# A change to a kernel

A Trainium2 kernel in raw Bass. Each change is traced through the code before it is run; then its result is given, and at the end why.

## The inputs

From the reference program:

~~~python
kernel_name = 'mk_macaron_d2_jaxref_r8_5182d2'
~~~

The reference program's inputs, by name, type and shape:

~~~text
L0_attn_hidden_states: float32 [2, 1024, 256]
L0_attn_Wq: float32 [256, 256]
L0_attn_Wk: float32 [256, 256]
L0_attn_Wv: float32 [256, 256]
L0_attn_Wo: float32 [256, 256]
L0_ffn_proj1: float32 [1024, 256]
L0_ffn_proj1_bias: float32 [1024]
L0_ffn_proj2: float32 [256, 1024]
L0_ffn_proj2_bias: float32 [256]
L0_ffn_gate_w: float32 [256, 8]
L1_attn_Wq: float32 [2048, 256]
L1_attn_Wk: float32 [512, 256]
L1_attn_Wv: float32 [512, 256]
L1_attn_Wo: float32 [256, 2048]
L1_attn_bo: float32 [256]
L1_ffn_W1: float32 [6, 1024, 256]
L1_ffn_B1: float32 [6, 1024]
L1_ffn_W2: float32 [6, 256, 1024]
L1_ffn_B2: float32 [6, 256]
L1_ffn_LN_G: float32 [5, 256]
L1_ffn_LN_B: float32 [5, 256]
~~~

## The kernel

This version passes the check below. Parts that the changes do not touch are left out, as marked.

~~~python
from contextlib import ExitStack
import concourse.bass as bass
import numpy as np
from concourse import mybir
from concourse.alu_op_type import AluOpType as ALU
PART = 128
BATCH, SEQ, DIM = 2, 1024, 256
TOKENS = BATCH * SEQ
HIDDEN = 1024
BLOCKS = 6
CHUNK = 512
CHUNKS = TOKENS // CHUNK
TILES = TOKENS // PART
TPC = CHUNK // PART
KD = DIM // PART
# ... lines 16 to 21 left out
GROUP = 4
GROUPS = BATCH * HEADS // GROUP
QT = SEQ // PART
# ... lines 25 to 46 left out
def build(nc, a):
# ... lines 48 to 51 left out
    with ctx:
        def sb(name, shape, dt=f32, stack=ctx):
            return stack.enter_context(nc.sbuf_tensor(name, shape, dt))
        def sem(name):
            return ctx.enter_context(nc.semaphore(name))
# ... lines 57 to 61 left out
        xTf = sb("xTf", [PART, KD, CHUNK])
# ... lines 63 to 128 left out
        ps = ctx.enter_context(nc.psum_tensor("ps", [PART, 8, CHUNK], f32))
# ... lines 130 to 183 left out
        exp_done = sem("exp_done")
# ... lines 185 to 192 left out
        misc_high = sem("misc_high")
        misc_free = sem("misc_free")
# ... lines 195 to 203 left out
        def phase(k):
            p = Phase()
            p.k, p.blocks, p.l1 = k, FFN_BLOCKS[k], FFN_BLOCKS[k] > 1
            p.g0, p.n0 = CHUNKS * sum(FFN_BLOCKS[:k]), sum(FFN_BLOCKS[:k])
            p.pre = k in PRE
            p.s0 = p.g0 + CHUNKS * sum(j in PRE for j in range(k + 1))
            p.entries = sum(j in PRE for j in range(k + 1))
            p.norms0 = p.s0 - (CHUNKS - 1) * p.entries
            if k == 3:
                p.s0, p.norms0 = p.s0 - EARLY, p.norms0 + 1
            p.tab = 1 if p.l1 else 0
            p.xb0 = CHUNKS * BLOCKS if k == 3 else 0
            p.last = "final" if k == 3 else "last"
            return p
        def walk(p, engine, step):
            def at(blk, c, par, kind):
                return p.g0 + CHUNKS * blk + c, p.s0 + CHUNKS * blk + c, c, blk, par, kind
            def block_steps(blk, par, kind, before):
# ... lines 222 to 227 stand in the diff
                        step(at(blk, c, par, kind), at(blk, c - 1, par, kind))
                    return
                with engine.Fori(1, CHUNKS) as c:
                    step(at(blk, c, par, kind), at(blk, c - 1, par, kind))
            par0, last = p.n0 % 2, p.blocks - 1
            block_steps(0, par0, p.last if last == 0 else "inner", None)
            if p.blocks > 1:
                with engine.Fori(0, (p.blocks - 2) // 2) as i:
# ... lines 236 to 241 stand in the diff
            return (p.g0 + CHUNKS * p.blocks - 1, p.s0 + CHUNKS * p.blocks - 1, CHUNKS - 1,
                    p.blocks - 1, (p.n0 + p.blocks - 1) % 2, p.last)
        def positive(v):
            return not isinstance(v, int) or v > 0
        def wait(e, semaphore, v):
            if positive(v):
                e.wait_ge(semaphore, v)
        def wait_apart(e, *waits):
            for _, v in waits:
                if not isinstance(v, int):
                    e.compute_val(v)
            e.wait_ge(in_loaded, 16 * N_IN)
            for semaphore, v in waits:
                wait(e, semaphore, v)
        def pe_transpose_chunk(pe, s):
            pe.wait_ge(xn_ready, s + 1)
            wait(pe, aff_done, s)
            for k in range(KD):
                for t in range(TPC):
                    last = nc.tensor.transpose(ps[:, TPS + k, t * PART:(t + 1) * PART],
                                               xn[:, t, k * PART:(k + 1) * PART], ident[:])
            last.then_inc(tr_ready, 1)
        def pe_step(pe, p, at, prev):
            g, s, c, blk, par, kind = at
# ... lines 266 to 268 left out
            else:
                pe.wait_ge(w_split, 4 * (p.n0 + blk + 1))
            pe.wait_ge(xT_ready, s - CHUNKS + 1)
            def mm1(j):
                wait(pe, gelu_done, HT * g + j + 1 - 4)
# ... lines 274 to 283 left out
            for j in range(HT):
# ... lines 285 to 289 left out
                elif prev is not None:
                    pe_second(pe, prev, HT - LAG + j)
                if opening and c == 1 and j == LAG:
                    pe_transpose_chunk(pe, p.s0 - 1)
            if opening and c == 0:
                pe_transpose_chunk(pe, p.s0 - 2)
            if prev is not None and prev[5] != "final":
                pe_transpose_chunk(pe, prev[1])
        def pe_second(pe, at, j):
            g, s, c, blk, par, kind = at
            pe.wait_ge(low_done, HT * g + j + 1)
            for t in range(TPC):
                if j == 0 and t % 2 == 0:
                    wait(pe, y_free, 2 * g - 1 + t // 2)
                for n, (hp, wp) in enumerate(PARTS):
                    last = nc.tensor.matmul(
                        y_ps[:, t, :], hid[:, hp, j % 4, t * PART:(t + 1) * PART],
                        w[par][:, wp, 1, j * DIM:(j + 1) * DIM],
                        start=j == 0 and n == 0 and t % 2 == 0, stop=j == HT - 1 and n == 2,
                        skip_group_check=True)
                if j == HT - 1 and t == 1:
# ... lines 311 to 322 stand in the diff
            for k in range(KD):
                last = nc.scalar.activation(xTf[:, k, :], ps[:, TPS + k, :], ACT.Identity,
                                            bias=bT[:, bass.ds(row * KD + k, 1)],
                                            scale=gT[:, bass.ds(row * KD + k, 1)])
            last.then_inc(aff_done, 1)
            wait_apart(act, (aff_done, s + 1))
            nc.scalar.activation(xT[:, 0, :, bass.ds(c * CHUNK, CHUNK)], xTf[:], ACT.Copy)\
                .then_inc(xTh_done, 1)
        def act_step(act, p, at, prev):
            g, s, c, blk, par, kind = at
            def gelu(j):
                wait_apart(act, (hid_ready, HT * g + j + 1),
                           (low_done, HT * g + j + 1 - 4))
                nc.scalar.activation(gel[:, j % 4, :], ps[:, HPS + j % 4, :], ACT.Gelu,
                                     bias=b1[:, bass.ds((p.tab + blk) * HT + j, 1)]).then_inc(gelu_done, 1)
            def high(j):
                act.wait_ge(gelu_done, HT * g + j + 1)
                wait(act, mm2_done, HT * g + j + 1 - 4)
                nc.scalar.activation(hid[:, 0, j % 4, :], gel[:, j % 4, :], ACT.Copy).then_inc(round_done, 1)
            for j in range(HT + 1):
# ... lines 343 to 346 left out
                if j == 3 and splits_next(p, kind):
                    act_split(act, p, at)
                if p.k == 0 and prev is None and 4 <= j < 8:
# ... lines 350 to 355 left out
        def dve_take(dve, p, at):
            g, s, c, blk, par, kind = at
            tiles = bass.ds(c * TPC, TPC)
            if p.l1:
                dve.wait_ge(xb_ready, p.xb0 + CHUNKS * blk + c + 1)
            for bank in range(2):
                two = slice(2 * bank, 2 * bank + 2)
                if p.l1:
                    add = xb[:, bass.ds(c * TPC + 2 * bank, 2), :]
                else:
                    add = rows[:, B2_0:B2_0 + 1, :].broadcast_to([PART, 2, DIM])
                if bank == 0:
                    dve.wait_ge(y_half, g + 1)
                else:
                    dve.wait_ge(mm2_done, HT * g + HT)
                nc.vector.tensor_tensor(rb[:, two, :], y_ps[:, two, :], add, ALU.add).then_inc(y_free, 1)
            dve.wait_ge(y_free, 2 * g + 2)
            if kind != "inner":
                nc.vector.scalar_tensor_tensor(x[:, tiles, :], rb[:], 0.5, x[:, tiles, :], ALU.mult, ALU.add)\
                    .then_inc(x_updated, 1)
                wait_apart(dve, (x_updated, CHUNKS * p.k + c + 1))
        def dve_norm(dve, s, c, inner, xb_made, before, chunks=1, early=False):
            n = [0]
            def link(ins):
                n[0] += 1
                ins.then_inc(dve_link, 1)
                links = before * NORM_LINKS
                if n[0] == 1:
                    wait_apart(dve, (dve_link, links + 1))
                else:
                    dve.wait_ge(dve_link, links + n[0])
            tiles = TPC * chunks
            def src(t):
                return rb[:, t, :] if inner else x[:, bass.ds(c * TPC + t, 1), :]
            def statistics():
                for t in range(tiles):
                    last = nc.vector.bn_stats(stats[:, t, :], src(t))
                link(last)
            def variance():
                for t in range(tiles):
                    last = nc.vector.bn_aggr(mv[:, t, :], stats[:, t, :])
                link(last)
                link(nc.vector.tensor_scalar(var[:, 0:tiles], mv[:, 0:tiles, 1], EPS, None, ALU.add))
                link(nc.vector.tensor_scalar(nt[:, 0:tiles].bitcast(i32), var[:, 0:tiles].bitcast(i32), 1, None,
                                             ALU.logical_shift_right))
                link(nc.vector.tensor_scalar(rstd[:, 0:tiles].bitcast(i32), nt[:, 0:tiles].bitcast(i32), -1.0,
                                             float(RSQRT_GUESS), ALU.mult, ALU.add))
            def newton():
                link(nc.vector.tensor_tensor(nt[:, 0:tiles], rstd[:, 0:tiles], rstd[:, 0:tiles], ALU.mult))
                link(nc.vector.scalar_tensor_tensor(nt[:, 0:tiles], nt[:, 0:tiles], -0.5, var[:, 0:tiles],
                                                    ALU.mult, ALU.mult))
                link(nc.vector.scalar_tensor_tensor(rstd[:, 0:tiles], nt[:, 0:tiles], 1.5, rstd[:, 0:tiles],
                                                    ALU.add, ALU.mult))
            def apply(chunk):
                assert n[0] == NORM_LINKS
                if not early:
                    wait(dve, tr_ready, s + chunk)
                elif chunk:
                    dve.wait_ge(misc_ready, uses(GROUPS - 1, "n", chunk, 2 * chunk - 1) + 1)
                if not isinstance(xb_made, int) or xb_made > 0:
                    wait(dve, xb_ready, xb_made + chunk)
                for t in range(TPC):
                    at = chunk * TPC + t
                    last = nc.vector.tensor_scalar(xn[:, t, :], src(at), mv[:, at, 0:1], rstd[:, at:at + 1],
                                                   ALU.subtract, ALU.mult)
                last.then_inc(xn_early if early else xn_ready, 1)
            return [statistics, variance, newton, newton, newton] + [lambda k=k: apply(k) for k in range(chunks)]
        def dve_low_input(dve, s, c):
            dve.wait_ge(xTh_done, s + 1)
            chunk = bass.ds(c * CHUNK, CHUNK)
            nc.vector.tensor_tensor(xT[:, 1, :, chunk], xTf[:], xT[:, 0, :, chunk].bitcast(f32),
                                    ALU.subtract).then_inc(xT_ready, 1)
        def dve_step(dve, p, at, prev):
            g, s, c, blk, par, kind = at
            def low(j):
                dve.wait_ge(round_done, HT * g + j + 1)
                nc.vector.tensor_tensor(hid[:, 1, j % 4, :], gel[:, j % 4, :],
                                        hid[:, 0, j % 4, :].bitcast(f32), ALU.subtract).then_inc(low_done, 1)
            parts, late, opening = [], [], first_block(p, at)
            if opening and c < 2:
                if c == 0:
# ... lines 437 to 444 stand in the diff
                    late.pop(0)()
                if opening and (c, j) == (1, 5):
                    dve_low_input(dve, p.s0 - 1, EARLY + 1)
                if p.k == 0 and prev is None and 5 <= j < 8:
                    dve_split_a0(dve, j - 5)
                    if j == 7:
                        dve_split_a0(dve, 3)
# ... lines 452 to 458 stand in the diff
                    parts = parts[2 if j >= 4 else 1:]
            assert not parts and not late
            if opening and c == 0:
                dve_low_input(dve, p.s0 - 2, EARLY)
            if prev is not None and prev[5] != "final":
                dve_low_input(dve, prev[1], prev[2])
        late_norm = []
        def dve_late_norm(dve, p):
            return dve_norm(dve, p.s0 - EARLY, EARLY, False, CHUNKS * BLOCKS + EARLY, p.norms0 - 1, EARLY)
        def dve_early_norm(dve, p):
            return dve_norm(dve, 0, 0, False, CHUNKS * BLOCKS, p.norms0 - 2, EARLY, True)
        def dve_entry(dve, p):
            if not p.pre or p.k == 3:
                return
            s = p.s0 - CHUNKS
            parts = dve_norm(dve, s, 0, False, 0, p.norms0 - 1, CHUNKS)
            for part in parts[:-CHUNKS]:
                part()
            for c in range(CHUNKS + 1):
                if c < CHUNKS:
                    parts[c - CHUNKS]()
# ... lines 480 to 493 stand in the diff
            nc.gpsimd.tensor_tensor(xb[:, bass.ds(c * TPC, TPC), :], xn[:], rows[:, B2_1:B2_1 + 1, :]
                                    .broadcast_to([PART, TPC, DIM]), ALU.add).then_inc(xb_ready, 1)
        def pool_xb(pool, s, c, blk, scaled):
            wait_apart(pool, (xn_ready, s + 1))
# ... lines 498 to 500 left out
            if blk is None:
                pool_residual(pool, c)
            else:
                nc.gpsimd.tensor_tensor(xb[:, tiles, :], xn[:], row(GAIN + blk), ALU.mult)\
                    .then_inc(xb_scaled, 1)
                wait_apart(pool, (xb_scaled, scaled + 1))
                nc.gpsimd.tensor_tensor(xb[:, tiles, :], xb[:, tiles, :], row(B2_1 + 1 + blk), ALU.add)\
# ... lines 508 to 512 left out
        def entry_high(act, p, quarters=range(4)):
            act.wait_ge(w_loaded, 16 * (p.n0 + 1))
            for q in quarters:
                nc.scalar.activation(quarter(w[p.n0 % 2][:, 0], q), quarter(entry_raw(p), q), ACT.Copy)\
                    .then_inc(w_high, 1)
        def entry_low(e, engine, p, quarters):
            for q in quarters:
                e.wait_ge(w_high, 4 * p.n0 + q + 1)
                engine.tensor_tensor(quarter(w[p.n0 % 2][:, 1], q), quarter(entry_raw(p), q),
                                     quarter(w[p.n0 % 2][:, 0], q).bitcast(f32), ALU.subtract).then_inc(w_split, 1)
        w_flat = [[w[p][:, part, :, :].rearrange("p h n -> p (h n)") for part in range(2)] for p in range(2)]
        wraw_flat = wraw[:, :, :].rearrange("p h n -> p (h n)")
        def splits_next(p, kind):
            return kind == "inner" or p.k == 1
        def act_split(act, p, at):
            g, s, c, blk, par, kind = at
            n, cols = p.n0 + blk + 1, bass.ds(c * HIDDEN, HIDDEN)
            wait_apart(act, (w_loaded, 16 * (n + 1)), (mm2_done, (n - 1) * (HT * CHUNKS)))
            nc.scalar.activation(w_flat[1 - par][0][:, cols], wraw_flat[:, cols], ACT.Copy).then_inc(w_high, 1)
        def dve_split(dve, p, at):
            g, s, c, blk, par, kind = at
            n, cols = p.n0 + blk + 1, bass.ds(c * HIDDEN, HIDDEN)
            wait_apart(dve, (w_high, 4 * n + c + 1))
            nc.vector.tensor_tensor(w_flat[1 - par][1][:, cols], wraw_flat[:, cols],
                                    w_flat[1 - par][0][:, cols].bitcast(f32), ALU.subtract).then_inc(w_split, 1)
        def pool_post(pool, p, at):
            g, s, c, blk, par, kind = at
            if p.k == 1:
                pool_xb(pool, s, c, None, None)
            elif p.l1 and kind == "inner":
                pool_xb(pool, s, c, blk, CHUNKS * blk + c + (CHUNKS * (BLOCKS - 1) if p.k == 3 else 0))
# ... lines 544 to 550 stand in the diff
                return 0
            if p.k == 1:
                return c
            if p.k == 2:
                return CHUNKS + CHUNKS * blk + c if kind == "inner" else CHUNKS * BLOCKS
            return CHUNKS * BLOCKS + CHUNKS + CHUNKS * blk + c
        S_PS, AV_PS, MISC_PS = 0, 6, 7
        T_BANKS = (4, 5)
        ORDER = dict(
            pe=("s6 wo3- s7 k0' m0 t2 t3 k1' v0' v1' q0' m1 m2 m3 t4 t5 q1' m4 t6 t7 m5 "
               "s0' s1' wo0 t8 m6 t9 wo1 t10 m7 s2' t11 w0' s3' m8 m9 m10 m11 s4' w1' "
# ... lines 562 to 595 left out
        def uses(i1, item, h, n):
            group = i1 + h // GROUP
            return A1_MISC * group + USES[which_group(group)][item, h % GROUP, n]
# ... lines 599 to 603 left out
        def p_rows(qt):
            whole, at = (p_lo, P_AT(qt)) if qt < 4 else (p_hi, P_AT(qt) - P_AT(4))
            return whole[:, at:at + (qt + 1) * PART]
        BANK_USED = {0: -1, 1: -1, 2: 0, 3: 0, 4: 2, 5: 4, 6: 5, 7: 6}
        def key_tile(m):
            qc, kt = (0, m) if m < 4 else (1, m - 4)
# ... lines 610 to 629 left out
        def opening_items(e, engine):
            p, at = phase(2), tail(phase(2))
            g, s, c = at[:3]
            if engine == "pe":
                def turned():
                    e.wait_ge(misc_free, uses(0, "w", 0, 1) + 1)
                    pe_transpose_chunk(e, s)
# ... lines 637 to 642 left out
            if engine == "act":
                return {("exp", 0, 6): [lambda: act_affine(e, s, c, 0)]}
            norm = dve_norm(e, s, c, False, xb_before(p, at), s - p.s0 + p.norms0)
            return {("v", 0, 0): [lambda: dve_take(e, p, at)], ("v", 0, 1): norm[:1], ("q", 0, 1): norm[1:2],
                    ("max", 0, 0): norm[2:3], ("max", 0, 1): norm[3:4], ("max", 0, 2): norm[4:5],
                    ("max", 0, 3): norm[5:], ("max", 0, 7): [lambda: dve_low_input(e, s, c)]}
        def closing_items(e, engine):
            p = phase(3)
            if engine == "act":
                return {("high", 3, 10): lambda: entry_high(e, p, (0, 1))}
            if engine == "dve":
                norm = dve_early_norm(e, p)
                def begin():
                    e.wait_ge(misc_free, A1_MISC * (GROUPS - 2))
                    norm[0]()
# ... lines 658 to 663 stand in the diff
            at = {"k": 0, "v": 1, "q": 2 + h, "o": 6 + h}[which] * DIM
            if which == "o":
                return w_o1[:, part, h * DIM:(h + 1) * DIM]
            return w_kvq[:, part, at + k * HD1:at + (k + 1) * HD1]
        A1_PIECE = {"k": 0, "v": 1, "q": 2, "o": 6}
        def pe_att(pe, i1):
            i, b, g = group_of(i1)
            def scores(h, qt):
                u, width = GROUP * i + h, (qt + 1) * PART
                wait(pe, exp_done, QT * u + BANK_USED[qt])
                if qt == 0:
                    pe.wait_ge(misc_free, uses(i1, "q", h, 1) + 1)
                base = score_banks(qt)[0]
                for bank in range((width + CHUNK - 1) // CHUNK):
                    n = min(CHUNK, width - bank * CHUNK)
                    dst = ps[:, base + bank, 0:n]
                    q, k = slice(qt * PART, (qt + 1) * PART), slice(bank * CHUNK, bank * CHUNK + n)
                    diagonal = bank == qt // 4
                    for x3, (qp, kp) in enumerate(PARTS):
                        last = nc.tensor.matmul(dst, q_sb[:, h % 2, qp, q], k_sb[:, kp, k],
                                                start=x3 == 0, stop=x3 == 2 and not diagonal)
                    if diagonal:
                        last = nc.tensor.matmul(ps[:, base + bank, n - PART:n], ident_b[:], mask_b[:],
                                                start=False, stop=True)
                last.then_inc(s_ready, 1)
            def transpose(h, m):
                u, (qc, kt, q0) = GROUP * i + h, key_tile(m)
                if kt == 0:
                    pe.wait_ge(exp_done, QT * u + 4 * qc + 4)
                wait(pe, pt_low, 12 * u + m - 1)
                for qi in range(q0, TPC):
                    last = nc.tensor.transpose(ps[:, T_BANKS[m % 2], qi * PART:(qi + 1) * PART],
                                               p_rows(4 * qc + qi)[:, kt * PART:(kt + 1) * PART], ident[:])
                last.then_inc(pt_ready, 1)
            def product(h, m):
                u, (qc, kt, q0) = GROUP * i + h, key_tile(m)
                if h == 0 and m in (0, 8):
                    pe.wait_ge(misc_free, uses(i1, "w", 0, m // 8) + 1)
                pe.wait_ge(pt_low, 12 * u + m + 1)
                if kt == 0:
                    wait(pe, ctx_low, 2 * u + qc)
                cols = slice(q0 * PART, CHUNK)
                for n, (vp, pp) in enumerate(PARTS):
                    last = nc.tensor.matmul(ps[:, AV_PS, cols], v_sb[:, vp, kt, :], pT[:, pp, m % PT_SLOTS, cols],
                                            start=kt == 0 and n == 0, stop=kt == 3 + 4 * qc and n == 2)
                last.then_inc(av_done, 1)
# ... lines 710 to 720 stand in the diff
                last.then_inc(misc_ready, 1)
            def transpose_early(h, n):
                c, k = n // KD, n % KD
                pe.wait_ge(xn_early, c + 1)
                wait(pe, misc_free, uses(i1, "n", h, n))
                for t in range(TPC):
                    last = nc.tensor.transpose(ps[:, MISC_PS, t * PART:(t + 1) * PART],
                                               xn[:, t, k * PART:(k + 1) * PART], ident[:])
                last.then_inc(misc_ready, 1)
            def transpose_values(h, r):
                wait(pe, misc_free, uses(i1, "w", h, r))
                for t in range(TPC):
                    last = nc.tensor.transpose(ps[:, MISC_PS, t * PART:(t + 1) * PART],
                                               xTf[:, r, t * PART:(t + 1) * PART], ident[:])
                last.then_inc(misc_ready, 1)
            def out_tiles(t0, weight, done):
                for t in range(2):
                    for n, (cp, wp) in enumerate(PARTS):
                        last = nc.tensor.matmul(ps[:, MISC_PS, t * DIM:(t + 1) * DIM],
                                                ctxT[:, cp, (t0 + t) * PART:(t0 + t + 1) * PART], weight(wp),
                                                start=t == 0 and n == 0, stop=n == 2, skip_group_check=True)
                last.then_inc(done, 1)
            def head_output(h, r):
                pe.wait_ge(ctx_low, 2 * (GROUP * i + h) + r // 2 + 1)
                pe.wait_ge(misc_free, uses(i1, "wo", h, r))
                pe.wait_ge(w1_split, 10 * i1 + 6 + h + 1)
                out_tiles(2 * r, lambda wp: a1_piece(wp, "o", h), misc_ready)
# ... lines 748 to 750 left out
        def act_att(act, i1):
            i, b, g = group_of(i1)
            def exp(h, qt):
                u = GROUP * i + h
                act.wait_ge(max_ready, QT * u + qt + 1)
                wait(act, pt_ready, 12 * (u - 1) + (12 if qt >= 4 else 4))
                nc.scalar.activation(p_rows(qt), score_view(qt), ACT.Exp,
                                     bias=negmax[:, h % 2, qt:qt + 1],
                                     accum_out=rowsum[:, h % 2, qt:qt + 1]).then_inc(exp_done, 1)
            def high(h, m):
                u, q0 = GROUP * i + h, key_tile(m)[2]
                act.wait_ge(pt_ready, 12 * u + m + 1)
                wait(act, av_done, 12 * u + m + 1 - PT_SLOTS)
                nc.scalar.activation(pT[:, 0, m % PT_SLOTS, q0 * PART:],
                                     ps[:, T_BANKS[m % 2], q0 * PART:],
                                     ACT.Copy).then_inc(pt_high, 1)
            def ctx_part(h, qc):
                u, cols = GROUP * i + h, slice(qc * CHUNK, (qc + 1) * CHUNK)
                act.wait_ge(av_done, 12 * u + 4 + 8 * qc)
                wait(act, misc_ready, uses(i1, "wo", h - 1, 2 * qc + 1) + 1)
                nc.scalar.activation(ctxT[:, 0, cols], ps[:, AV_PS, :], ACT.Copy).then_inc(ctx_high, 1)
            def projected(which, h, half):
                act.wait_ge(misc_ready, uses(i1, which, h, half) + 1)
                if which == "w":
                    wait(act, av_done, 12 * GROUP * i - 4 * (1 - half))
                    dst = v_sb[:, 0, 4 * half:4 * half + 4, :].rearrange("p t n -> p (t n)")
# ... lines 777 to 783 stand in the diff
                nc.scalar.activation(xT[:, 0, k, c * CHUNK:(c + 1) * CHUNK], ps[:, MISC_PS, :], ACT.Copy)\
                    .then_inc(misc_high, 1)
            return dict(exp=exp, high=high, c=ctx_part, n=early,
                        q=lambda h, half: projected("q", h, half), k=lambda h, half: projected("k", h, half),
                        w=lambda h, half: projected("w", h, half))
        def dve_att(dve, i1):
            i, b, g = group_of(i1)
            def maximum(h, qt):
                dve.wait_ge(s_ready, QT * (GROUP * i + h) + qt + 1)
                nc.vector.tensor_reduce(negmax[:, h % 2, qt:qt + 1], score_view(qt), AX.X, ALU.max,
                                        negate=True).then_inc(max_ready, 1)
            def inverse(h, qt):
                dve.wait_ge(exp_done, QT * (GROUP * i + h) + qt + 1)
                nc.vector.reciprocal(rowinv[:, h % 2, qt:qt + 1], rowsum[:, h % 2, qt:qt + 1])\
                    .then_inc(inv_ready, 1)
            def low(h, m):
                q0 = key_tile(m)[2]
                dve.wait_ge(pt_high, 12 * (GROUP * i + h) + m + 1)
                nc.vector.tensor_tensor(pT[:, 1, m % PT_SLOTS, q0 * PART:],
                                        ps[:, T_BANKS[m % 2], q0 * PART:],
                                        pT[:, 0, m % PT_SLOTS, q0 * PART:].bitcast(f32),
                                        ALU.subtract).then_inc(pt_low, 1)
            def ctx_part(h, qc):
                u, cols = GROUP * i + h, slice(qc * CHUNK, (qc + 1) * CHUNK)
                dve.wait_ge(ctx_high, 2 * u + qc + 1)
                nc.vector.tensor_tensor(ctxT[:, 1, cols], ps[:, AV_PS, :],
                                        ctxT[:, 0, cols].bitcast(f32), ALU.subtract).then_inc(ctx_low, 1)
            def projected(which, h, half):
                dve.wait_ge(misc_high, A1_HIGHS * i1 + HIGHS[which_group(i1)][which, h, half] + 1)
# ... lines 813 to 823 stand in the diff
                if h == 0 and r == 0:
                    dve.wait_ge(bo_added, CHUNKS)
                for t in range(2):
                    dst = x[:, bass.ds(b * QT + 2 * r + t, 1), :].rearrange("p o e -> p (o e)")
                    last = nc.vector.scalar_tensor_tensor(dst, ps[:, MISC_PS, t * DIM:(t + 1) * DIM],
                                                          rowinv[:, h % 2, 2 * r + t:2 * r + t + 1], dst,
                                                          ALU.mult, ALU.add)
                last.then_inc(misc_free, 1)
            def early(h, n):
                c, k = n // KD, n % KD
                cols = slice(c * CHUNK, (c + 1) * CHUNK)
                dve.wait_ge(misc_high, A1_HIGHS * i1 + HIGHS[which_group(i1)]["n", h, n] + 1)
                nc.vector.tensor_tensor(xT[:, 1, k, cols], ps[:, MISC_PS, :], xT[:, 0, k, cols].bitcast(f32),
                                        ALU.subtract).then_inc(misc_free, 1)
# ... lines 838 to 840 left out
        def last_use(piece):
            return max(n + 1 for uses_ in USES for (which, h, _), n in uses_.items()
                       if which not in "wn" and piece == A1_PIECE["o" if which == "wo" else which] + h)
        a1_raw = wraw_flat.rearrange("p (n e) -> p n e", e=DIM)
        def pool_split_a1(pool, i, first, pieces=range(10)):
            wait_apart(pool, (w1_loaded, 16 * (i + 1)))
            for piece in pieces:
# ... lines 848 to 853 left out
                nc.gpsimd.tensor_tensor(tile[:, 1, cols], a1_raw[:, piece, :], tile[:, 0, cols].bitcast(f32),
                                        ALU.subtract).then_inc(w1_split, 1)
# ... lines 856 to 869 left out
        def act_split_a0(act, piece):
            act.wait_ge(a_loaded, 16)
            tile, to, of = a0_split(piece)
            nc.scalar.activation(tile[:, 0, to], xb_flat[:, of], ACT.Copy).then_inc(a_high, 1)
        def dve_split_a0(dve, piece):
            tile, to, of = a0_split(piece)
# ... lines 876 to 878 left out
        def pool_rope_a0(pool):
            def low_part(n):
                pool.wait_ge(rope_high, n + 1)
                nc.gpsimd.tensor_tensor(rope_hl[:, 1, n % 2, :], rope[:, 2, n % 2, :],
                                        rope_hl[:, 0, n % 2, :].bitcast(f32), ALU.subtract).then_inc(rope_low, 1)
# ... lines 884 to 886 left out
            for n in range(N_PIECES):
# ... lines 888 to 901 left out
                if n == V_FROM + 4:
                    pool.wait_ge(proj_ready, 16)
                    pool.wait_ge(v_ready, QT // 2)
# ... lines 905 to 908 left out
        def sp_project_a0(sp, load):
# ... lines 910 to 920 left out
            def load_maxima(g):
                sp.wait_ge(ring_free, RING.index(("N", g)) + 1)
                for h in range(GROUP):
                    for part in range(2):
                        row = h % 2 * HROW + STACK + part
                        sp.dma_start(QK[g % 3][0][row:row + 1, h // 2, :].rearrange("o (t n) -> o t n", n=PART)
                                     .bitcast(f32),
                                     nmT[h * QT:(h + 1) * QT, g % 2, part, :].bitcast(f32))\
# ... lines 929 to 944 left out
            for g in range(GROUPS):
                load_maxima(g)
                if g == 0:
                    sp.wait_ge(k_ones, 3)
                    load_heads(2)
# ... lines 950 to 957 stand in the diff
        AV0_PS = 6
        def plan_a0():
            todo, last_t = [], T_GROUP * GROUPS
            def rows_of(j):
# ... lines 962 to 990 left out
            def rows_beside(i, half):
# ... lines 992 to 994 left out
                elif j == last_t + 1:
                    todo.append(("N", GROUPS - 1))
            for i in range(steps + AV_LAG):
                if i < steps:
                    todo += [("T", i // len(TILE_STEPS), i % len(TILE_STEPS), p) for p in range(2)]
                rows_beside(i, 0)
                if i >= AV_LAG:
# ... lines 1002 to 1008 stand in the diff
                            b = g // GROUP
                            for n in range(4):
                                late.setdefault(i + 2 + n // 2, []).append(("E", b, n // 2, n % 2))
                                late.setdefault(i + 4 + n // 2, []).append(("O", b, n))
# ... lines 1013 to 1025 left out
        def tile_step(s):
            qc, kt = TILE_STEPS[s]
            q0 = max(0, kt - 4 * qc) * PART
            return qc, kt, q0, CHUNK - q0, kt >= 4 * qc
        def row_step(u):
            qt, kc = ROW_STEPS[u]
            return qt, kc, min(CHUNK, (qt + 1) * PART - kc * CHUNK), kc == qt // 4
        def ring_bank(item):
            n = RING.index(item)
            return n, ps[:, RING_PS[n % 3], :]
        def pe_attend_a0(pe):
            def ring(item):
                n, bank = ring_bank(item)
                wait(pe, ring_free, n - 2)
# ... lines 1040 to 1063 left out
            def values(m):
# ... lines 1065 to 1067 left out
                wait(pe, v_taken, m)
# ... lines 1069 to 1078 left out
            def rows(g, u, p):
# ... lines 1080 to 1084 left out
                dst = [ring(("U", g, u, p, a)) for a in range(2)]
# ... lines 1086 to 1096 left out
            def tiles(g, s, p):
                qc, kt, q0, width, diagonal = tile_step(s)
# ... lines 1099 to 1103 left out
                wait(pe, t_exp, i - 1)
                dst = [ps[:, 2 * p + a, 0:width] for a in range(2)]
                for a in range(2):
                    stack = slice(a * HROW, a * HROW + STACK + 2)
                    last = nc.tensor.matmul(dst[a], QK[g % 3][1][stack, p, kt * PART:(kt + 1) * PART],
                                            QK[g % 3][0][stack, p, qc * CHUNK + q0:(qc + 1) * CHUNK],
                                            start=True, stop=not diagonal)
                for part in range(2 if diagonal else 0):
                    for a in range(2):
                        last = causal(a, dst[a], 1, part)
                last.then_inc(t_ready, 1)
            def weighted(g, s):
                qc, kt, q0, width, _ = tile_step(s)
                step = len(TILE_STEPS) * g + s
# ... lines 1118 to 1121 left out
                if kt == 0:
                    wait(pe, ctx_taken, 2 * g + qc)
                for h in range(GROUP):
                    mine = slice(32 * h, 32 * h + 32)
                    at = (g % GROUP * GROUP + h) * VW
# ... lines 1127 to 1133 stand in the diff
                pe.wait_ge(max_joined, g + 1)
                nc.tensor.transpose(dst[:, 0:PART], nmx[:, g % 2, :], ident[:]).then_inc(ring_ready, 1)
            def turn_context(g, qc):
                dst = ring(("C", g, qc))
                pe.wait_ge(ctx_taken, 2 * g + qc + 1)
                for t in range(TPC):
                    last = nc.tensor.transpose(dst[:, t * PART:(t + 1) * PART],
                                               ctx_raw[:, qc, t * PART:(t + 1) * PART], ident[:])
                last.then_inc(ring_ready, 1)
            def turn_back(b, k, half):
                dst = ring(("E", b, k, half))
                pe.wait_ge(ring_free, RING.index(("C", GROUP * b + GROUP - 1, 1)) + 1)
                for t in range(TPC):
                    last = nc.tensor.transpose(dst[:, t * PART:(t + 1) * PART],
                                               ctx_n[:, TPC * half + t, k * PART:(k + 1) * PART], ident[:])
                last.then_inc(ring_ready, 1)
            def output(b, r):
                dst = ring(("O", b, r))
# ... lines 1152 to 1154 left out
                for t in range(2):
                    tok = slice((2 * r + t) * PART, (2 * r + t + 1) * PART)
                    for cp, wp in PARTS:
                        for k in range(KD):
                            last = nc.tensor.matmul(dst[:, t * DIM:(t + 1) * DIM], ctxT0[:, cp, k, tok],
                                                    w_o[:, wp, k * DIM:(k + 1) * DIM], start=first,
                                                    stop=(cp, wp) == (0, 0) and k == KD - 1, skip_group_check=True)
                            first = False
                last.then_inc(ring_ready, 1)
            run_a0(dict(S=second_tail, P=piece, V=values, G=lambda: pe_transpose_chunk(pe, tail(phase(0))[1]),
                        U=rows, T=tiles, A=weighted, N=turn_maxima, C=turn_context, E=turn_back, O=output))
        def act_attend_a0(act):
            def tiles(g, s, p):
# ... lines 1168 to 1170 left out
                wait(act, av0_done, step - P_STEPS + 1)
                nc.scalar.activation(PT0[step % P_STEPS][:, 2 * p:2 * p + 2, 0:width],
                                     ps[:, 2 * p:2 * p + 2, 0:width], ACT.Exp).then_inc(t_exp, 1)
            def take_context(g, qc):
                act.wait_ge(av0_done, len(TILE_STEPS) * g + 8 * qc + 4)
                if g:
                    act.wait_ge(ring_ready, RING.index(("C", g - 1, qc)) + 1)
                nc.scalar.activation(ctx_raw[:, qc, :], ps[:, AV0_PS, :], ACT.Copy).then_inc(ctx_taken, 1)
            def high_maxima(g):
                n, src = ring_bank(("N", g))
# ... lines 1181 to 1183 left out
                nc.scalar.activation(nmT[:, g % 2, 0, :], src[0:GROUP * QT, 0:PART], ACT.Copy).then_inc(ring_high, 1)
            def high_context(b, k, half):
                n, src = ring_bank(("E", b, k, half))
# ... lines 1187 to 1191 left out
            def values(m):
                act.wait_ge(v_ready, m + 1)
                nc.scalar.activation(
                    v_f[:, 2 * m:2 * m + 2, 0:HEADS * VW].rearrange("p t (h d) -> p t h d", h=HEADS)[:, :, :, 0:HD0],
                    ps[:, AV0_PS, :].rearrange("p (t h d) -> p t h d", t=2, h=HEADS), ACT.Copy).then_inc(v_taken, 1)
# ... lines 1197 to 1207 left out
        def dve_attend_a0(dve):
            def rows(g, u, p):
# ... lines 1210 to 1212 left out
                for a in range(2):
                    n, src = ring_bank(("U", g, u, p, a))
# ... lines 1215 to 1218 left out
            def join_maxima(g):
                dve.wait_ge(ring_free, RING.index(("U", g, len(ROW_STEPS) - 1, 1, 1)) + 1)
# ... lines 1221 to 1223 left out
            def low_maxima(g):
                _, src = ring_bank(("N", g))
                dve.wait_ge(ring_high, BY_BOTH.index(("N", g)) + 1)
                nc.vector.tensor_tensor(nmT[:, g % 2, 1, :], src[0:GROUP * QT, 0:PART],
                                        nmT[:, g % 2, 0, :].bitcast(f32), ALU.subtract).then_inc(ring_free, 1)
            def normalise(g, qc):
                n, src = ring_bank(("C", g, qc))
                src = src.rearrange("p (t h d) -> p t h d", t=TPC, h=GROUP)
# ... lines 1232 to 1243 left out
            def low_context(b, k, half):
                _, src = ring_bank(("E", b, k, half))
# ... lines 1246 to 1249 left out
            def output(b, r):
                n, src = ring_bank(("O", b, r))
                dst = x[:, b * QT + 2 * r:b * QT + 2 * r + 2, :]
# ... lines 1253 to 1343 left out
        def _(pool):
# ... lines 1345 to 1354 left out
            for k in range(PHASES):
                p = phase(k)
                if k == 1:
                    pool_rope_a0(pool)
                if k == 3:
                    pool.wait_ge(mm2_done, HT * (p.g0 - CHUNKS))
                    pool_split_a1(pool, 0, True, range(6))
                    pool.wait_ge(mm2_done, HT * p.g0)
# ... lines 1363 to 1373 left out
                        pool.wait_ge(xn_early, c + 1)
                        pool_residual(pool, c)
                if p.pre:
                    entry_low(pool, nc.gpsimd, p, range(4))
                if k == 3:
# ... lines 1379 to 1385 stand in the diff
            act.wait_ge(tab_ready, 1)
            for k in range(PHASES):
                p = phase(k)
                if k == 1:
                    act_attend_a0(act)
                if k == 3:
                    attention(act, "act", act_att)
                    act.wait_ge(av_done, 12 * GROUP * GROUPS)
                    entry_high(act, p, (2, 3))
                if p.pre and k != 3:
                    x_ready(act, k)
# ... lines 1397 to 1404 stand in the diff
            for k in range(PHASES):
                p = phase(k)
                if k == 1:
                    dve_attend_a0(dve)
                if k == 3:
# ... lines 1410 to 1413 left out
                walk(p, dve, lambda at, prev: dve_step(dve, p, at, prev))
                dve_tail(dve, p)
        @block.tensor
        def _(pe):
            pe.wait_ge(in_loaded, 16 * N_IN)
            for k in range(PHASES):
                p = phase(k)
# ... lines 1421 to 1425 left out
                pre_posts(pe, k, lambda p, s, c: pe_transpose_chunk(pe, s))
                walk(p, pe, lambda at, prev: pe_step(pe, p, at, prev))
# ... lines 1428 to 1450 left out
    row, col, half = np.arange(PART)[:, None] % HROW, np.arange(PART)[None], PART // 2
# ... lines 1452 to 1486 left out
~~~

## The check

Each version is built for the chip and then run in the instruction-level simulator with its race detector on. The run must end, and the outputs must be finite and agree with the reference within bounds. A version can fail by a data race, a semaphore race, a deadlock, NaN or inf, wrong values, a read of memory that it has not written, or a refusal by the build. The simulator fills memory that was never written with NaN and refuses most reads of bytes that still belong to an earlier tile.

## Change 1, to the kernel above

~~~diff
--- before.py
+++ after.py
@@ -222,6 +222,8 @@
                 prev = None
                 if before:
                     prev = at(blk - 1, CHUNKS - 1, 1 - par, before)
+                elif p.k == 2:
+                    prev = tail(phase(1))
                 step(at(blk, 0, par, kind), prev)
                 if p.k == 3 and isinstance(blk, int) and blk == 0:
                     for c in range(1, CHUNKS):
@@ -236,6 +238,8 @@
                     block_steps(1 + 2 * i, 1 - par0, "inner", "inner")
                     block_steps(2 + 2 * i, par0, "inner", "inner")
                 block_steps(last, (par0 + last) % 2, p.last, "inner")
+        def owner(p, at):
+            return phase(1) if p.k == 2 and isinstance(at[0], int) and at[0] < p.g0 else p
         def first_block(p, at):
             return p.k == 3 and isinstance(at[3], int) and at[3] == 0
         def tail(p):
@@ -311,12 +315,10 @@
                     last.then_inc(y_half, 1)
             last.then_inc(mm2_done, 1)
         def pe_tail(pe, p):
-            if p.k in (0, 2):
+            if p.k != 3:
                 return
             for j in range(HT - LAG, HT):
                 pe_second(pe, tail(p), j)
-            if p.last != "final":
-                pe_transpose_chunk(pe, tail(p)[1])
         def act_affine(act, s, c, row):
             wait_apart(act, (tr_ready, s + 1),
                        (xT_ready, s))
@@ -437,8 +439,9 @@
                     late_norm.extend(dve_late_norm(dve, p))
                 late = late_norm[:-1] if c == 0 else late_norm[-1:]
             if prev is not None and prev[5] != "final":
-                parts = dve_norm(dve, prev[1], prev[2], prev[5] == "inner", xb_before(p, prev),
-                                 prev[1] - p.s0 + p.norms0)
+                of = owner(p, prev)
+                parts = dve_norm(dve, prev[1], prev[2], prev[5] == "inner", xb_before(of, prev),
+                                 prev[1] - of.s0 + of.norms0)
             for j in range(HT):
                 low(j)
                 if late and (c == 0 or j == 0):
@@ -452,7 +455,7 @@
                 if j == 4 and splits_next(p, kind):
                     dve_split(dve, p, at)
                 if j == 1 and prev is not None:
-                    dve_take(dve, p, prev)
+                    dve_take(dve, owner(p, prev), prev)
                 if 2 <= j < 6:
                     for part in parts[:2 if j >= 4 else 1]:
                         part()
@@ -480,14 +483,8 @@
                 if c > 0:
                     dve_low_input(dve, s + c - 1, c - 1)
         def dve_tail(dve, p):
-            g, s, c, blk, par, kind = tail(p)
-            if p.k in (0, 2):
-                return
-            dve_take(dve, p, tail(p))
-            if p.last != "final":
-                for part in dve_norm(dve, s, c, False, xb_before(p, tail(p)), s - p.s0 + p.norms0):
-                    part()
-                dve_low_input(dve, s, c)
+            if p.k == 3:
+                dve_take(dve, p, tail(p))
         xb_flat = xb[:, :, :].rearrange("p t e -> p (t e)")
         xb_raw = xb_flat.rearrange("p (h n) -> p h n", h=2)
         def pool_residual(pool, c):
@@ -544,7 +541,7 @@
         def pool_step(pool, p, at, prev):
             g, s, c, blk, par, kind = at
             if prev is not None:
-                pool_post(pool, p, prev)
+                pool_post(pool, owner(p, prev), prev)
         def xb_before(p, at):
             g, s, c, blk, par, kind = at
             if p.k == 0:
@@ -658,6 +655,8 @@
                 return {("max", 0, 6): begin, ("max", 0, 7): norm[1], ("low", 0, 3): norm[2], ("low", 0, 6): norm[3],
                         ("low", 0, 8): norm[4], ("max", 1, 1): norm[5], ("max", 2, 1): norm[6]}
             return {}
+        def projection_bank(which, half):
+            return S_PS + (which == "v") if which in ("k", "v") and half else MISC_PS
         def group_of(i1):
             return i1, i1 // (GROUPS // BATCH), i1 % (GROUPS // BATCH)
         def a1_piece(part, which, h=0, k=0):
@@ -710,11 +709,16 @@
             def project(which, h, half):
                 pe.wait_ge(w1_split, 10 * i1 + A1_PIECE[which] + h + 1)
                 pe.wait_ge(xT_ready, S_ATT[1] - (2 if isinstance(i1, int) and i1 == 0 else 0))
-                wait(pe, misc_free, uses(i1, which, h, half))
+                if projection_bank(which, half) != MISC_PS:
+                    wait(pe, exp_done, QT * GROUP * i - 1)
+                elif (which, h, half) in (("v", 0, 0), ("q", 0, 0)):
+                    pe.wait_ge(misc_free, uses(i1, which, h, half) - 1)
+                else:
+                    wait(pe, misc_free, uses(i1, which, h, half))
                 first = True
                 for wp, xp in PARTS:
                     for k in range(KD):
-                        last = nc.tensor.matmul(ps[:, MISC_PS, :], a1_piece(wp, which, h, k),
+                        last = nc.tensor.matmul(ps[:, projection_bank(which, half), :], a1_piece(wp, which, h, k),
                                                 xT[:, xp, k, bass.ds(b * SEQ + half * CHUNK, CHUNK)],
                                                 start=first, stop=(wp, xp) == (0, 0) and k == KD - 1)
                         first = False
@@ -777,7 +781,8 @@
                 else:
                     wait(act, s_ready, QT * (GROUP * i + h - (which == "q")))
                     dst = (k_sb if which == "k" else q_sb[:, h % 2])[:, 0, half * CHUNK:(half + 1) * CHUNK]
-                nc.scalar.activation(dst, ps[:, MISC_PS, :], ACT.Copy).then_inc(misc_high, 1)
+                src = ps[:, projection_bank(which, half), :]
+                nc.scalar.activation(dst, src, ACT.Copy).then_inc(misc_high, 1)
             def early(h, n):
                 c, k = n // KD, n % KD
                 act.wait_ge(misc_ready, uses(i1, "n", h, n) + 1)
@@ -813,11 +818,11 @@
                 cols = slice(half * CHUNK, (half + 1) * CHUNK)
                 whole, rest = (v_sb[:, part, 4 * half:4 * half + 4, :].rearrange("p t n -> p (t n)") if which == "w"
                                else (k_sb if which == "k" else q_sb[:, h % 2])[:, part, cols] for part in (0, 1))
-                nc.vector.tensor_tensor(rest, ps[:, MISC_PS, :], whole.bitcast(f32), ALU.subtract)\
-                    .then_inc(misc_free, 1)
+                src = ps[:, projection_bank(which, half), :]
+                nc.vector.tensor_tensor(rest, src, whole.bitcast(f32), ALU.subtract).then_inc(misc_free, 1)
             def take_values(h, half):
                 dve.wait_ge(misc_ready, uses(i1, "v", h, half) + 1)
-                nc.vector.tensor_copy(xTf[:, half, :], ps[:, MISC_PS, :]).then_inc(misc_free, 1)
+                nc.vector.tensor_copy(xTf[:, half, :], ps[:, projection_bank("v", half), :]).then_inc(misc_free, 1)
             def add_head(h, r):
                 dve.wait_ge(misc_ready, uses(i1, "wo", h, r) + 1)
                 dve.wait_ge(inv_ready, QT * (GROUP * i + h) + 2 * r + 2)
@@ -950,8 +955,8 @@
                     load(1, 0, xb_raw)
                 elif g < GROUPS - 2:
                     load_heads(g + 2)
-        TILE_STEPS = [(qc, kt) for qc in range(2) for kt in range(4 * qc + 4)]
-        ROW_STEPS = [(3, 0), (2, 0), (1, 0), (0, 0), (7, 1), (6, 1), (5, 1), (4, 1), (4, 0), (5, 0), (6, 0), (7, 0)]
+        TILE_STEPS = [(0, kt) for kt in range(4)] + [(1, kt) for kt in (0, 5, 1, 6, 2, 7, 3, 4)]
+        ROW_STEPS = [(4, 0), (0, 0), (5, 0), (6, 0), (3, 0), (2, 0), (1, 0), (4, 1), (7, 0), (6, 1), (7, 1), (5, 1)]
         T_GROUP = 2 * len(TILE_STEPS)
         AHEAD, AV_LAG = 8, 1
         RING_PS = (4, 5, 7)
@@ -1002,7 +1007,7 @@
                     g, s = divmod(i - AV_LAG, len(TILE_STEPS))
                     todo.append(("A", g, s))
                     qc, kt = TILE_STEPS[s]
-                    if kt == 4 * qc + 3:
+                    if (qc, kt) in ((0, 3), TILE_STEPS[-1]):
                         todo.append(("X", g, qc))
                         late.setdefault(i + 1, []).append(("C", g, qc))
                         if qc and g % GROUP == GROUP - 1:
@@ -1127,7 +1132,7 @@
                     last = nc.tensor.matmul(ps[mine, AV0_PS, q0:q0 + width],
                                             v_f[:, g // GROUP * QT + kt, at:at + 32],
                                             PT0[step % P_STEPS][:, h, 0:width], start=kt == 0,
-                                            stop=kt == 4 * qc + 3, skip_group_check=True)
+                                            stop=(qc, kt) in ((0, 3), TILE_STEPS[-1]), skip_group_check=True)
                 last.then_inc(av0_done, 1)
             def turn_maxima(g):
                 dst = ring(("N", g))
@@ -1379,7 +1384,6 @@
                     for c in range(EARLY, CHUNKS):
                         pool_xb(pool, p.s0 - CHUNKS + c, c, None, None)
                 walk(p, pool, lambda at, prev: pool_step(pool, p, at, prev))
-                pool_post(pool, p, tail(p))
         @block.scalar
         def _(act):
             act.wait_ge(in_loaded, 16 * N_IN)
@@ -1397,8 +1401,6 @@
                     entry_high(act, p)
                 pre_posts(act, k, lambda p, s, c: act_affine(act, s, c, 0))
                 walk(p, act, lambda at, prev: act_step(act, p, at, prev))
-                if k == 1:
-                    act_affine(act, tail(p)[1], CHUNKS - 1, 0)
         @block.vector
         def _(dve):
             dve.wait_ge(ident_ready, 3)
~~~

### Trace

1. Hunks in order.
- `walk`: phase 2's first step gets `prev = tail(phase(1))`.
- `owner` maps that prev to phase 1.
- `pe_tail`: acts in phase 3 only.
- `dve_step`: the norm's and take's phase arguments go through `owner`.
- `dve_tail`: phase 3 only. `pool_step`: uses `owner`.
- `projection_bank`: k half 1 goes to bank 0, v half 1 to bank 1. `project` gets new waits; ACT and DVE readers take the new bank.
- `TILE_STEPS` and `ROW_STEPS` are reordered; the "X" and `stop` conditions follow.
- The Pool tail post and the ACT tail affine are removed.

2. Which tail work moves? The phase 1 tail has c=3, blk=0, kind "last". In phase 2's first `pe_step`, the printed `elif prev is not None` branch runs `pe_second(pe, prev, HT - LAG + j)`, and the end runs `pe_transpose_chunk(pe, prev[1])`. That replaces both parts of the old `pe_tail`. `w[par]` in the tail uses par 1 (n0=1 if phase 0 has one block), while phase 2 starts at the other parity. The weights survive if the next split waits for them: `act_split` in phase 2, n=3, waits for `mm2_done` at 2·HT·CHUNKS, which covers the whole of phase 1. The wait has the form already used between inner blocks.

3. Can phase 2 read xT too early? `pe.wait_ge(xT_ready, s - CHUNKS + 1)` at c=0 asks for phase 1's chunk 0; at c=3 it asks for phase 1's chunk 3. Chunk 3 is transposed at the end of step c=0, so its producers precede step 3 on every queue. This assumes no pre-norm in phase 2, which is consistent with Pool building phase 2's residual from phase 1.

4. Counts under `owner`. `dve_take` gets phase 1: `p.l1` is false, `rows[B2_0]` is added, and `x_updated` is awaited at 4·1+3+1 = 8. Passing phase 2 would have been wrong there, and `owner` prevents it. `xb_before` returns c = 3. The norm index is s − s0 + norms0 with phase 1's own values, so `dve_link` counts stay consecutive. `at[0]` and `p.g0` are integers in this call, since block 0 and c=0 are Python values; loop registers fall to the `else p` case.

5. Does Pool lose a post? Phases 0 and 2 have kind "last", and phase 3 "final"; `pool_post` acts only for k == 1 or an inner kind. Only phase 1's tail mattered. It runs in phase 2's first `pool_step`, which raises `xb_ready` to 4. At phase 2 step c=1 the norm of chunk 0 waits for CHUNKS = 4, and phase 2's take of chunk 3 needs `xb_ready` 4. Neither precedes that post.

6. Does the affine keep row 0? The removed call used row 0. The `act_step` lines that choose the row for `prev` are left out. Phase 1's earlier steps passed the same kind "last" through them, but whether the choice goes by kind or by phase is not printed. This remains a small risk.

7. New projection banks. Does bank 0 or 1 still hold scores when k1 or v1 is written? From `BANK_USED`, qt=0 and qt=1 wait for 8u−1, qt=4 waits for 8u+2, qt=6 for 8u+5, and qt=7 for 8u+6. These counts match qt 0, 1, 4 and 6 on banks 0 and 1, and qt 7 on banks 2 and 3. The new wait is QT·GROUP·i − 1 = 8u−1 for the group's first u: every exp but the previous qt=7 has finished. For i=1 that is 31. The PE order prints `s7 k0' ... k1' v0' v1'`, so no earlier-head score write to banks 0 or 1 follows.

8. Do the new group's scores overwrite the projections? `scores` at qt=0 waits for `misc_free` at uses(q,h,1)+1. DVE frees in use order, and q1' comes after k1' and v1'. DVE's read of k half 1 follows ACT's through `misc_high`; v half 1 is read by DVE alone. Both reads have ended before s0 and s1.

9. Group 0: the wait is −1 and is skipped. Are banks 0 and 1 idle? If they hold hidden tiles, the phase 2 tail's `pe_second` waits for `low_done`, which comes after gelu has read them. If they held y, `dve_take` at ("v",0,0) would be too late. Score banks 0–3 are rewritten by s6 and s7 with no wait for the opening affine at ("exp",0,6), so TPS is outside them. Four hidden banks, two y banks and two TPS banks then make hidden at 0–3 likely, if HPS is contiguous as its indexing shows. The constants themselves are left out, but this placement closes the overwrite.

10. MISC bank reuse. Order k0, k1 (bank 0), v0, v1 (bank 1), q0. v0 waits uses−1, which includes k0's free and excludes k1's. q0 waits uses−1, which includes v0's free and excludes v1's. Then q1 waits in full. Example offsets: k0=0, v0=2 needs 1, q0=4 needs 3. `misc_ready` and `misc_free` are each raised by one queue in order for these items, so no count is met by another item. The group variants left out must keep this adjacency; the printed order does.

11. Could k1 deadlock on exp 6? s6 precedes it on PE, and the exp's `pt_ready` need concerns the previous head. Nothing printed makes that exp require k1.

12. Tile order: (1,0),(1,5),(1,1),(1,6),(1,2),(1,7),(1,3),(1,4). kt=0 comes first with q0=0 and width 512, so `start` clears and writes all columns. kt=5 adds to columns 128–511, kt=7 to 384–511, and kt=4 ends on all 512. "X" and `stop` sit on (1,4), the twelfth, which matches `av0_done` 12g+12. P is exponentiated against maxima known beforehand, so the order changes only rounding.

13. Row order: all twelve pairs are still present, each once. `join_maxima` waits for the last index. Whether the left-out row lines store each pair separately, and whether early (4,0) suits the projection order, is unseen. Max itself is order-independent.

14. Forecast: the riskiest new access is the k half 1 projection into bank 0. It is closed by `exp_done` at 8u−1 on one side and the q1 `misc_free` wait on the other. No fault appears in the printed lines; the remaining risk lies in left-out schedules and the affine row choice. A pass is expected.

Verdict before the run: it passes the check (chance of passing: 80 in 100).

### Result

The version passed the check. It also gave the right result on a Trainium2 chip.

## Why change 1 passed

A near version deadlocked:

~~~text
DeadlockException: Deadlock detected!
simulate(): machine quiescent with 18 timeline(s) still parked — deadlock:
  Core 0: PE waits for ACT, ACT waits for PE.
  The program has branches, so an instruction said to be still to come may never run.
  Core 0: PE is stuck at I-12592 (Matmult, kernel.py:1145): ctx_taken (Sem149) is 1 and must be >= 2. ACT I-1405 (Activation, kernel.py:1183) would add 1, but ACT is stu
~~~

From that version to this one:

~~~diff
--- before.py
+++ after.py
@@ -1008,5 +1008,5 @@
                     todo.append(("A", g, s))
                     qc, kt = TILE_STEPS[s]
-                    if kt == 4 * qc + 3:
+                    if (qc, kt) in ((0, 3), TILE_STEPS[-1]):
                         todo.append(("X", g, qc))
                         late.setdefault(i + 1, []).append(("C", g, qc))
~~~

The reordered `TILE_STEPS` could most easily have broken the hand-over of the attention context. `take_context` waits for `av0_done` at `len(TILE_STEPS) * g + 8 * qc + 4`, so for g=0, qc=1 it needs 12: all twelve tile steps. Queued at the twelfth step, the item comes behind all of them. The new list ends with (1,4) at index 11, and (1,7) has moved to index 9. `(qc, kt) in ((0, 3), TILE_STEPS[-1])` queues "X" at index 11, and "C" follows one trip later.

The near version kept `kt == 4 * qc + 3`, which is met at (1,7), index 9. It queued "X" at i=10 and "C" at i=11. The last weighted product, index 11, is only queued at i=12. At "X" ACT needs `av0_done` 12. At "C" PE stops on `pe.wait_ge(ctx_taken, 2 * g + qc + 1)`, which is 2, before it has issued that product. The message shows exactly this: `ctx_taken` is 1 and must be >= 2, with PE and ACT waiting on each other. The message is cut before it names ACT's wait, so `av0_done` is the likely one, taken from the code.

The deciding rule is in the code: a queue that waits in order must not be given a wait before the work that meets it.

The trace in hindsight. The forecast was right. Step 12 decided the reordering: it places "X" and the `stop` condition on (1,4), the twelfth step, and matches that to `av0_done` at 12g+12. It did not follow what the old condition would do on ACT and PE. Step 2 supposes one block in phase 0. Step 6 leaves the affine's row open, step 9 infers where the hidden banks lie, step 10 leans on group variants left out, and step 13 on unseen row lines. The correct result in the simulator and on the chip speaks for these on the tested inputs, without showing the lines themselves.

To carry over. When a list of steps is reordered, check every condition that marks the last step by its value, and compare the place where the consumer is queued with the count it waits for.
